# A change to a kernel

A Trainium2 kernel in raw Bass. Each change is traced through the code before it is run; then its result is given, and at the end why.

## The inputs

From the reference program:

~~~python
kernel_name = 'mk_seq_postln_d1_jaxref_r8_bd0da1'
_drawn_inputs = setup_inputs
def setup_inputs(seed: int=0):
    np.random.seed(seed)
    _w = jnp.asarray
    def _L0_attn_setup():
        import jax, jax.numpy as jnp
        import numpy as np
        B, T, D, H = (4, 256, 128, 16)
        HD = D // H
        EPS = 1e-05
        NEG = 10000000000.0
        key = jax.random.key(seed)
        k1, k2, k3 = jax.random.split(key, 3)
        return {'target': jax.random.normal(k1, (B, T, D), dtype=jnp.float32), 'w_qkv': jax.random.normal(k2, (D, 3 * D), dtype=jnp.float32) * 0.02, 'w_proj': jax.random.normal(k3, (D, D), dtype=jnp.float32) * (0.02 / np.sqrt(24.0)), 'b_proj': jnp.zeros((D,), dtype=jnp.float32), 'ln_gamma': jnp.ones((D,), dtype=jnp.float32), 'ln_beta': jnp.zeros((D,), dtype=jnp.float32)}
    _L0_attn_in = _L0_attn_setup()
    def _L0_ffn_setup():
        import jax, jax.numpy as jnp
        import numpy as np
        B, S, D, E, F = (2, 128, 128, 14, 256)
        key = jax.random.key(seed)
        k0, k1, k2, k3 = jax.random.split(key, 4)
        h = jax.random.normal(k0, (B, S, D), jnp.float32)
        gate_w = jax.random.normal(k1, (E, D), jnp.float32) * 0.02
        w1 = jax.random.normal(k2, (E, D, F), jnp.float32) * (1.0 / np.sqrt(D).astype(np.float32))
        b1 = jnp.zeros((E, F), jnp.float32)
        w2 = jax.random.normal(k3, (E, F, D), jnp.float32) * (1.0 / np.sqrt(F).astype(np.float32))
        b2 = jnp.zeros((E, D), jnp.float32)
        return {'h': h, 'gate_w': gate_w, 'w1': w1, 'b1': b1, 'w2': w2, 'b2': b2}
    _L0_ffn_in = _L0_ffn_setup()
    _d = {'L0_attn_target': _L0_attn_in['target'], 'L0_attn_w_qkv': _L0_attn_in['w_qkv'], 'L0_attn_w_proj': _L0_attn_in['w_proj'], 'L0_attn_b_proj': _L0_attn_in['b_proj'], 'L0_attn_ln_gamma': _L0_attn_in['ln_gamma'], 'L0_attn_ln_beta': _L0_attn_in['ln_beta'], 'L0_ffn_gate_w': _L0_ffn_in['gate_w'], 'L0_ffn_w1': _L0_ffn_in['w1'], 'L0_ffn_b1': _L0_ffn_in['b1'], 'L0_ffn_w2': _L0_ffn_in['w2'], 'L0_ffn_b2': _L0_ffn_in['b2']}
    _x0 = _d['L0_attn_target']
    _d['L0_attn_target'] = jax.random.normal(jax.random.fold_in(jax.random.key(seed), 1), (16, 256, 128), dtype=_x0.dtype)
    del _x0
    return _d
def setup_inputs(seed=0):
    import zlib
    import numpy as np
    out = dict(_drawn_inputs(seed))
    spreads = {'L0_attn_b_proj': (0.0, 0.1),
     'L0_attn_ln_gamma': (1.0, 0.2),
     'L0_attn_ln_beta': (0.0, 0.1),
     'L0_ffn_b1': (0.0, 0.349),
     'L0_ffn_b2': (0.0, 0.1)}
    factors = {'L0_attn_w_qkv': 8.0, 'L0_attn_w_proj': 8.0}
    for name, (base, spread) in spreads.items():
        noise = np.random.default_rng([zlib.crc32(name.encode()), seed]).standard_normal(out[name].shape)
        drawn = base * np.exp(spread * noise) if base else spread * noise
        out[name] = jnp.asarray(drawn.astype(out[name].dtype))
    for name, factor in factors.items():
        out[name] = (out[name] * factor).astype(out[name].dtype)
    return out
~~~

## The kernel

This version passes the check below. Parts that the changes do not touch are left out, as marked.

~~~python
from contextlib import ExitStack
import concourse.bass as bass
from concourse import mybir
F32 = mybir.dt.float32
BF16 = mybir.dt.bfloat16
U32 = mybir.dt.uint32
I32 = mybir.dt.int32
ALU = mybir.AluOpType
ACT = mybir.ActivationFunctionType
X = mybir.AxisListType.X
P = 128
H = 16
EPS = 1e-5
NEG = -1e30
def after(eng, sem, count):
    if not isinstance(count, int) or count > 0:
        eng.wait_ge(sem, count)
def transformer_layer(nc, x, w_qkv, w_proj, b_proj, ln_gamma, ln_beta, gate_w, w1, b1, w2, b2, out):
    B, T, D = x.shape
    E, _, F = w1.shape
    HD = D // H
    SCALE = float(HD) ** -0.5
    TT = T // P
    NT = B * TT
# ... lines 25 to 27 left out
    assert D == P and T == 2 * P and H * HD == P
    N = B * T
    REGION = N + P
# ... lines 31 to 36 stand in the diff
        return not isinstance(s, int) or 0 <= s < TILES
    sorted_rows = nc.dram_tensor("sorted_rows", (E * REGION + P, ROW), F32, kind="Internal").ap()
    results = nc.dram_tensor("results", (2 * N, D), F32, kind="Internal").ap()
    x_tiles = x.rearrange("b (i p) d -> b p i d", p=P)
    out_chunks = out.rearrange("(c b) (i p) d -> c p (b i) d", b=2, p=P)
    with ExitStack() as ctx:
        def sb(name, shape, dt=F32):
            return ctx.enter_context(nc.sbuf_tensor(name, shape, dt))
        def ps(name, shape, dt=F32):
            return ctx.enter_context(nc.psum_tensor(name, shape, dt))
        def sem(name):
            return ctx.enter_context(nc.semaphore(name))
# ... lines 49 to 63 left out
        bias2 = sb("bias2", [P, E * D])
        earlier = sb("earlier", [P, P], BF16)
        ones_bf = sb("ones_bf", [P, P], BF16)
        region_at = sb("region_at", [P, E])
# ... lines 68 to 74 stand in the diff
        part_h = sb("part_h", [P, 2, T], BF16)
        part_m = sb("part_m", [P, 2, T], BF16)
        part_l = sb("part_l", [P, 2, T], BF16)
# ... lines 78 to 104 left out
        x2_all = sb("x2_all", [P, B, TT * D])
# ... lines 106 to 113 left out
        seen = sb("seen", [P, E], BF16)
# ... lines 115 to 118 left out
        pad_row = sb("pad_row", [P, E], I32)
        rounded = sb("rounded", [P, E], I32)
        tiles_i = sb("tiles_i", [P, E], I32)
        tiles = sb("tiles", [P, E])
        ones_e = sb("ones_e", [P, E])
        tiles_end = sb("tiles_end", [P, E])
        ended = sb("ended", [P, E])
        skip = sb("skip", [P, E])
        skipped = sb("skipped", [P, E])
# ... lines 128 to 134 stand in the diff
        exp2 = sb("exp2", [P, NT])
        esum = sb("esum", [P, NT])
        wgt = sb("wgt", [P, NT, 2])
        rows = sb("rows", [P, XR, ROW])
# ... lines 139 to 149 stand in the diff
        rstd3 = sb("rstd3", [P, CH])
        S = [ps(f"S{i}", [P, 1024]) for i in range(2)]
        M = [ps(f"M{i}", [P, 512]) for i in range(2)]
        O = ps("O", [P, 512])
        G = ps("G", [P, 512])
        G_bf = G[:, :].bitcast(BF16)
# ... lines 156 to 214 left out
        numbered = sem("numbered")
        iotas = sem("iotas")
        chosen_done = sem("chosen_done")
        both_done = sem("both_done")
        seen_done = sem("seen_done")
# ... lines 220 to 223 left out
        scattered = [sem(f"scattered{i}") for i in range(3)]
        counts_ready = sem("counts_ready")
        table = sem("table")
# ... lines 227 to 233 stand in the diff
        rows_turned = sem("rows_turned")
        rows_copied = sem("rows_copied")
# ... lines 236 to 241 stand in the diff
        h_ready = sem("h_ready")
# ... lines 243 to 254 stand in the diff
                body(t, t % 3, t // 3)
            with eng.Fori(0, (LAST - FIRST) // 3) as i:
                for k in range(3):
                    body(i * 3 + (FIRST + k), (FIRST + k) % 3, i + (FIRST + k) // 3)
            for t in range(LAST, B + 5):
                body(t, t % 3, t // 3)
        def run_tiles(eng, body):
            for s in range(XR):
                body(s, s % XR, s // XR)
            with eng.Fori(0, TILES // XR - 1) as i:
                for k in range(XR):
# ... lines 266 to 271 stand in the diff
            if p % 2:
                M_UNITS.append((0, 2 * p - 2, 4))
# ... lines 274 to 278 left out
        def wait_apart(eng, sem, count, *more):
            if not isinstance(count, int):
                count = eng.to_reg(count)
            elif count <= 0:
                return
# ... lines 284 to 289 stand in the diff
            sp.dma_start(wqk_raw[:, :], w_qkv).then_inc(weights_in, 16)
            sp.dma_start(gate_raw[:, :], gate_w).then_inc(weights_in, 16)
            sp.dma_start(wproj[:, :], w_proj).then_inc(weights_in, 16)
            for to, row in ((bproj_all, b_proj), (gamma_all, ln_gamma), (beta_all, ln_beta)):
                sp.dma_start(to[:, :], row.rearrange("(o d) -> o d", o=1).broadcast_to([P, D])).then_inc(weights_in, 16)
            def body(t, r, lap):
                if on(t):
                    after(sp, xT_ready, t - 2)
                    sp.dma_start(xin[:, r], x_tiles[t]).then_inc(x_in[r], 16)
                if on(t - 2):
                    after(sp, residuals, 2 * (t - 4))
                    sp.dma_start(xres[:, (r - 2) % 3], x_tiles[t - 2]).then_inc(xres_in[(r - 2) % 3], 16)
                if on(t):
                    stepped = t + 1 if isinstance(t, int) else sp.to_reg(t + 1)
                    after(sp, s_ready, NP * (t - 2))
                    for done, parts in (
                        (h_split, ((q_stack, part_h, 0, (0, 1, 3)), (k_stack, part_h, 1, (0, 2, 4)))),
                        (m_split, ((q_stack, part_m, 0, (2, 5)), (k_stack, part_m, 1, (1, 5)))),
                        (l_split, ((q_stack, part_l, 0, (4,)), (k_stack, part_l, 1, (3,)))),
                    ):
                        sp.wait_ge(done, stepped)
                        if done is h_split and isinstance(t, int) and t == 0:
                            sp.wait_ge(consts_p, 3)
                        for stack, part, which, places in parts:
                            for n in places:
                                sp.dma_start(stack[HD * n:HD * n + HD, r], part[:, which]).then_inc(stacked, 16)
# ... lines 316 to 351 stand in the diff
            pool.memset(causal_neg[:, :], 0.0).then_inc(consts, 1)
            pool.memset(minus_half[:, :], -0.5).then_inc(consts, 1)
# ... lines 354 to 359 left out
            pool.memset(v_aug[:, :, :, :, HD:HD + 1], 1.0).then_inc(consts, 1)
            pool.wait_ge(consts, 7)
# ... lines 362 to 375 stand in the diff
                for u in range(NP):
                    s, n = s_unit(t, u)
                    if on(s):
                        wait_apart(pool, exp_done, NP * s + n + 1)
                        for at, step in ((0, T), (2 * T, P)):
                            diag = probs[:, n, at:at + 2 * step].rearrange("p (h q) -> p h q", h=2)[:, :, 0:P]
                            last = pool.affine_select(out=diag, in_=diag, compare_op=ALU.is_ge, fill=0.0, base=0,
                                                      pattern=[[0, 2], [1, P]], channel_multiplier=-1)
                        last.then_inc(masked, 1)
                    if u == 0 and on(t - 4):
                        pool.wait_ge(var_done, t - 3)
                        pool.tensor_tensor(rstd[:, :], var_eps[:, :], minus_half[:, 0:TT], ALU.pow).then_inc(rstd_done, 1)
                    if u == 1 and on(t - 4):
                        pool.wait_ge(yn_done, t - 3)
                        pool.tensor_tensor(yg[:, :, :], yn[:, :, :], gamma_all[:, None, :].broadcast_to([P, TT, D]),
                                           ALU.mult).then_inc(yg_done, 1)
                        pool.wait_ge(yg_done, t - 3)
                        pool.tensor_tensor(ys[:, :, :], yg[:, :, :], x_beta[:, :, :], ALU.add).then_inc(ys_done, 1)
                    if u == 3 and on(t):
                        after(pool, stacked, 16 * 12 * t)
                        pool.wait_ge(m_split, t + 1)
                        pool.tensor_tensor(part_l[:, :, :], rest[:, :, :], part_m[:, :, :], ALU.subtract).then_inc(l_split, 1)
                    if u == 3 and on(t - 4):
                        pool.wait_ge(var2_done, t - 3)
                        pool.tensor_tensor(rstd2[:, :], var_eps2[:, :], minus_half[:, 0:TT], ALU.pow).then_inc(rstd2_done, 1)
                    if u == 4 and on(t - 3):
                        pool.wait_ge(xres_in[r], 16 * lap)
                        after(pool, y_ready, t - 3)
                        xr = xres[:, (r - 3) % 3]
                        pool.tensor_tensor(x_bproj[:, :, :], xr, bproj_all[:, None, :].broadcast_to([P, TT, D]),
                                           ALU.add).then_inc(residuals, 1)
                        after(pool, ys_done, t - 3)
                        pool.tensor_tensor(x_beta[:, :, :], xr, beta_all[:, None, :].broadcast_to([P, TT, D]),
                                           ALU.add).then_inc(residuals, 1)
                    if u in (1, 3, 5, 6) and on(t - 5):
                        n = (1, 3, 5, 6).index(u)
# ... lines 412 to 417 stand in the diff
            def send(s, q, turn):
# ... lines 419 to 430 stand in the diff
            act.dma_start(by_expert[:, :, 0:F], w1.rearrange("e d f -> d e f")).then_inc(experts_in, 16)
            act.dma_start(layer2[:, :].rearrange("p (e c d) -> p e c d", e=E, c=FC),
# ... lines 433 to 436 left out
            act.dma_start(bias2[:, :], b2.rearrange("(o e) d -> o (e d)", o=1).broadcast_to([P, E * D])).then_inc(experts_in, 16)
            act.wait_ge(consts, 8)
            def body(t, r, lap):
                for u in range(NP):
                    s, n = s_unit(t, u)
                    if on(s):
                        act.wait_ge(s_ready, NP * s + n + 1)
                        after(act, pv_done, 4 * s - 4 + n // 2 + 1)
                        act.activation(probs[:, n], S[n % 2][:, 0:3 * T], ACT.Exp, scale=SCALE).then_inc(exp_done, 1)
                    if u == 1 and on(t):
                        act.wait_ge(xT_ready, t + 1)
                        act.copy(xT[:, r], G[:, 0:T]).then_inc(xT_copied, 1)
                    if u == 2 and on(t):
                        act.wait_ge(qk_ready, t + 1)
                        after(act, stacked, 16 * 12 * t)
                        act.copy(part_h[:, :, :], G[:, :].rearrange("p (w q) -> p w q", w=2)).then_inc(h_split, 1)
# ... lines 453 to 459 left out
                    if u == 3 and on(t):
                        act.wait_ge(v_ready, t + 1)
                        act.copy(v_aug[:, r, :, :, 0:HD],
                                 G[:, 0:T].rearrange("p (i h d) -> p i h d", i=TT, h=H)).then_inc(v_copied, 1)
                    if u == 5 and on(t - 4):
                        act.wait_ge(x2T_ready, t - 3)
                        act.copy(x2T[:, (r - 4) % 3], G[:, 0:T]).then_inc(x2T_copied, 1)
                        act.wait_ge(x2_done, t - 3)
                        act.copy(x2[:, (r - 4) % 3, 1, :, 0:D], x2[:, (r - 4) % 3, 0, :, 0:D]).then_inc(x2_twice, 1)
                    if u == 6 and on(t - 3):
                        act.wait_ge(on_turned, t - 2)
                        act.copy(heads_n_t[:, :], G[:, 0:T]).then_inc(on_copied, 1)
                    if u == 6 and on(t - 4):
                        act.copy(x2_all[:, t - 4].rearrange("p (i d) -> p i d", i=TT), x2[:, (r - 4) % 3, 0, :, 0:D]).then_inc(x2_kept, 1)
# ... lines 474 to 484 left out
            def layers(s, q, turn):
                if is_tile(s):
                    act.wait_ge(rows_turned, s + 1)
                    after(act, h_ready, 2 * s - 2)
                    act.copy(rows_t[:, q % 2], (G, O)[q % 2][:, 0:P]).then_inc(rows_copied, 1)
                if is_tile(s - 1):
                    after(act, layer2_done, s - 2)
                    for f in range(FC):
                        act.wait_ge(h_ready, FC * (s - 1) + f + 1)
# ... lines 494 to 505 stand in the diff
            dve.memset(k_stack[SHIFT:P, :], 1.0).then_inc(consts_p, 1)
            dve.memset(ones_bf[:, :], 1.0).then_inc(numbered, 1)
            dve.memset(ones_e[:, :], 1.0).then_inc(numbered, 1)
            dve.memset(seen[:, :], 0.0).then_inc(seen_done, 1)
# ... lines 510 to 515 stand in the diff
            dve.wait_ge(iotas, 4)
            dve.tensor_copy(tile_no[:, :], tile_no_i[:, :]).then_inc(numbered, 1)
            dve.wait_ge(gate_turned, 1)
            dve.tensor_copy(gate_t[:, :], G[:, 0:E]).then_inc(consts_v, 1)
            def body(t, r, lap):
                for u in range(NP):
                    if u == 0 and on(t - 5):
                        dve.wait_ge(rank_ready, t - 4)
                        dve.tensor_tensor(row_of[:, :, :], G[:, 0:TT * E].rearrange("p (i e) -> p i e", i=TT),
                                          region_at[:, None, :].broadcast_to([P, TT, E]), ALU.add).then_inc(rank_read, 1)
                        dve.tensor_tensor(seen[:, :], seen[:, :], both[:, 0], ALU.add).then_inc(row_done, 1)
                        dve.wait_ge(rank_read, t - 4)
                        for i in range(TT):
                            dve.tensor_tensor(row_chosen[:, 2 * i:2 * i + 2], chosen[:, i],
                                              row_of[:, i, None, :].broadcast_to([P, 2, E]), ALU.mult).then_inc(row_done, 1)
                        dve.wait_ge(row_done, (TT + 2) * (t - 5) + TT + 1)
                        dve.tensor_reduce(row_f[:, :], row_chosen[:, :, :], X, ALU.add).then_inc(row_done, 1)
                        dve.tensor_tensor(seen[:, :], seen[:, :], both[:, 1], ALU.add).then_inc(seen_done, 1)
# ... lines 534 to 539 stand in the diff
                            dve.bn_stats(stats[:, i], y[:, i]).then_inc(stats_done, 1)
                        for i in range(TT):
# ... lines 542 to 544 left out
                        dve.tensor_scalar(var_eps[:, :], moments[:, :, 1], EPS, None, ALU.add).then_inc(var_done, 1)
                    if u < NM // 2 and on(t - 1):
                        for i in (2 * u, 2 * u + 1):
                            half, h0, nh = M_UNITS[i]
# ... lines 549 to 551 left out
                            dve.tensor_reduce(row_max[:, (r - 1) % 3, h0:h0 + nh, half],
                                              M[i % 2][:, :].rearrange("p (h k) -> p h k", h=nh), X, ALU.max).then_inc(m_reduced, 1)
# ... lines 554 to 564 left out
                    if u == 2 and on(t - 4):
                        dve.wait_ge(ys_done, t - 3)
                        for i in range(TT):
                            dve.bn_stats(stats2[:, i], ys[:, i]).then_inc(stats2_done, 1)
# ... lines 569 to 572 left out
                        dve.tensor_scalar(var_eps2[:, :], moments2[:, :, 1], EPS, None, ALU.add).then_inc(var2_done, 1)
# ... lines 574 to 592 left out
                    if u == 6 and on(t - 1):
# ... lines 594 to 598 left out
                        dve.scalar_tensor_tensor(out=shift[:, b, 1], in0=row_max[:, b], scalar=-1.0, in1=shift[:, b, 0],
                                                 op0=ALU.mult, op1=ALU.subtract).then_inc(shift_made, 1)
                    if u == 7 and on(t - 4):
# ... lines 602 to 604 left out
                        dve.tensor_copy(logits[:, (r - 4) % 3], G[:, T:T + TT * E].rearrange("p (i e) -> p i e", i=TT)).then_inc(logits_done, 1)
# ... lines 606 to 615 left out
                        for k in range(2):
                            dve.tensor_tensor(chosen[:, :, k], top_i_f[:, :, k, None].broadcast_to([P, TT, E]),
                                              expert_no[:, None, :].broadcast_to([P, TT, E]), ALU.is_equal).then_inc(chosen_done, 1)
                        dve.wait_ge(chosen_done, 2 * (t - 3))
                        dve.tensor_tensor(both[:, :, :], chosen[:, :, 0], chosen[:, :, 1], ALU.add).then_inc(both_done, 1)
                    if u == 7 and on(t - 3):
# ... lines 622 to 624 left out
                        dve.tensor_tensor(y[:, :, :], G[:, 0:T].rearrange("p (i d) -> p i d", i=TT), x_bproj[:, :, :],
                                          ALU.add).then_inc(y_ready, 1)
            run(dve, body)
            dve.wait_ge(top_kept, 2 * B)
# ... lines 629 to 631 left out
            dve.tensor_scalar(esum[:, :], exp2[:, :], 1.0, None, ALU.add).then_inc(wt, 1)
            dve.wait_ge(wt, 1)
# ... lines 634 to 641 stand in the diff
            wait_apart(dve, table, 2)
# ... lines 643 to 649 stand in the diff
            dve.tensor_tensor(skipped[:, :], ended[:, :], skip[:, :], ALU.mult).then_inc(table, 1)
            dve.tensor_reduce(n_ended[:, :], ended[:, :], X, ALU.add).then_inc(table, 1)
            dve.wait_ge(table, 8)
# ... lines 653 to 707 stand in the diff
            pe.wait_ge(weights_in, 96)
            pe.transpose(G[:, 0:E], gate_raw[:, :], ident[0:E, 0:E]).then_inc(gate_turned, 1)
            pe.wait_ge(consts_v, 2)
            def scores(t, r, s, n):
                after(pe, exp_done, NP * s + n - 1)
# ... lines 713 to 724 left out
            def maxima(t, r, i):
                half, h0, nh = M_UNITS[i]
# ... lines 727 to 738 left out
            def values(t, r, s, k):
# ... lines 740 to 745 left out
                at = (k % 2) * T
# ... lines 747 to 756 left out
            def body(t, r, lap):
                for u in range(NP):
# ... lines 759 to 761 left out
                    if u == 0 and on(t - 5):
                        pe.wait_ge(both_done, t - 4)
                        pe.wait_ge(seen_done, t - 4)
                        if on(t - 4):
                            pe.wait_ge(y_ready, t - 3)
                        for i in range(TT):
                            rank = G[:, i * E:i * E + E]
                            pe.matmul(rank, earlier[:, :], both[:, i], start=True, stop=False, skip_group_check=True)
                            for j in range(i):
                                pe.matmul(rank, ones_bf[:, :], both[:, j], start=False, stop=False, skip_group_check=True)
                            last = pe.matmul(rank, ones_bf[:, :], seen[:, :], start=False, stop=True, skip_group_check=True)
# ... lines 773 to 778 stand in the diff
                        elif on(t - 2):
                            pe.wait_ge(shift_copied, t - 1)
# ... lines 781 to 783 left out
                        for i in range(TT):
                            last = pe.transpose(G[:, i * P:i * P + P], xin[:, r, i], ident[:, :])
# ... lines 786 to 803 left out
                    if u in (4, 5) and on(t - 3):
# ... lines 805 to 810 left out
                        after(pe, o_normed, 2 * (t - 3) + i)
                        for k in range(4):
                            last = pe.transpose(G[:, k * P:k * P + P], heads_t[:, k, i * P:i * P + P], ident[:, :])
# ... lines 814 to 819 stand in the diff
                            pe.wait_ge(y_ready, t - 3)
                        for i in range(TT):
                            last = pe.transpose(G[:, i * P:i * P + P], x2[:, (r - 4) % 3, 0, i, 0:D], ident[:, :])
                        last.then_inc(x2T_ready, 1)
                    if u == 6 and on(t - 4):
                        pe.wait_ge(x2T_copied, t - 3)
                        for i in range(TT):
                            last = pe.matmul(G[:, T + i * E:T + i * E + E], x2T[:, (r - 4) % 3, i * P:i * P + P], gate_t[:, :],
# ... lines 828 to 854 left out
            run(pe, body)
            pe.wait_ge(seen_done, B + 1)
            pe.wait_ge(rank_read, B)
            pe.matmul(G[:, 0:E], ones_bf[:, :], seen[:, :], start=True, stop=True).then_inc(counts_ready, 1)
            pe.wait_ge(tile_f_done, 2)
# ... lines 860 to 870 stand in the diff
                    after(pe, rows_copied, s - 1)
                    pe.transpose((G, O)[q % 2][:, 0:P], rows[:, q, 0:D], ident[:, :]).then_inc(rows_turned, 1)
                if is_tile(s - 1):
                    pe.wait_ge(rows_copied, s)
                    pe.wait_ge(layer_now, s)
                    after(pe, gelu_done, FC * (s - 2))
                    for f in range(FC):
# ... lines 878 to 884 stand in the diff
                        last = pe.matmul(M[q % 2][:, 0:D], hT[:, q % 2, f], layer2[:, bass.ds(e * F + f * P, D)],
                                         start=(f == 0), stop=(f == FC - 1))
# ... lines 887 to 890 left out
_OUTS = [((16, 256, 128), 'float32')]
def kernel(**inputs):
# ... lines 893 to 907 left out
    got = tuple(r.results[0][f"out_{i}_dram"] for i in range(len(_OUTS)))
    return got[0]
~~~

## The check

Each version is built for the chip and then run in the instruction-level simulator with its race detector on. The run must end, and the outputs must be finite and agree with the reference within bounds. A version can fail by a data race, a semaphore race, a deadlock, NaN or inf, wrong values, a read of memory that it has not written, or a refusal by the build. The simulator fills memory that was never written with NaN and refuses most reads of bytes that still belong to an earlier tile.

## Change 1, to the kernel above

~~~diff
--- before.py
+++ after.py
@@ -31,6 +31,11 @@
     ROW = D + 1
     XR = 6
     TILES = -(-(2 * N // P + E - 1) // XR) * XR
+    PADS = TT + 1
+    EXPERT_BITS = 4
+    BLOCK_BITS = 10
+    assert E <= 1 << EXPERT_BITS and EXPERT_BITS * XR <= 24
+    assert REGION % P == 0 and E * (REGION // P) < 1 << BLOCK_BITS and XR % 2 == 0
     def on(s):
         return not isinstance(s, int) or 0 <= s < B
     def is_tile(s):
@@ -68,7 +73,9 @@
         tile_no = sb("tile_no", [P, 1])
         tile_no_i = sb("tile_no_i", [P, 1], I32)
         place = sb("place", [P, B, TT, 2], U32)
-        pad = sb("pad", [P, ROW])
+        pad = sb("pad", [P, PADS, ROW])
+        expert_unit = sb("expert_unit", [1, XR])
+        block_unit = sb("block_unit", [1, 2])
         xin = sb("xin", [P, 3, TT, D])
         xres = sb("xres", [P, 3, TT, D])
         xT = sb("xT", [P, 3, T])
@@ -128,7 +135,12 @@
         n_ended = sb("n_ended", [P, 1])
         n_skipped = sb("n_skipped", [P, 1])
         tile_f = sb("tile_f", [P, 2])
-        tile_i = sb("tile_i", [1, 2, P], I32)
+        expert_part = sb("expert_part", [1, TILES])
+        block_part = sb("block_part", [1, TILES])
+        expert_sum = sb("expert_sum", [1, TILES // XR])
+        block_sum = sb("block_sum", [1, TILES // 2])
+        expert_word = sb("expert_word", [1, TILES // XR], I32)
+        block_word = sb("block_word", [1, TILES // 2], I32)
         CH = 2 * TT
         NCH = NT // CH
         diff = sb("diff", [P, NT])
@@ -139,11 +151,13 @@
         rows_t = sb("rows_t", [P, 2, P])
         now1 = sb("now1", [P, 3, F + FC])
         hT = sb("hT", [P, 2, FC, P])
-        y_rows = sb("y_rows", [P, XR, D])
+        y_rows = sb("y_rows", [P, XR, ROW])
         late = q_stack[:, :, :, :].rearrange("p r h q -> p (r h q)").bitcast(F32)
         got = late[:, 0:4 * CH * D].rearrange("p (c k i d) -> p c k i d", c=2, k=2, d=D)
-        first, acc, summed, clipped, x3, fin = (
-            late[:, (4 + n) * CH * D:(5 + n) * CH * D].rearrange("p (i d) -> p i d", d=D) for n in range(6))
+        first, acc, clipped = (
+            late[:, (4 + n) * CH * D:(5 + n) * CH * D].rearrange("p (i d) -> p i d", d=D) for n in range(3))
+        x3, fin = (late[:, (7 + 2 * n) * CH * D:(9 + 2 * n) * CH * D].rearrange("p (c i d) -> p c i d", c=2, d=D)
+                   for n in range(2))
         stats3 = sb("stats3", [P, CH, 6])
         moments3 = sb("moments3", [P, CH, 2])
         var_eps3 = sb("var_eps3", [P, CH])
@@ -227,7 +241,9 @@
         pad_rows_done = sem("pad_rows_done")
         tile_f_done = sem("tile_f_done")
         tile_turned = sem("tile_turned")
-        tile_i_done = sem("tile_i_done")
+        tile_parts = sem("tile_parts")
+        tile_sums = sem("tile_sums")
+        words_done = sem("words_done")
         padded = sem("padded")
         rows_in = [sem(f"rows_in{i}") for i in range(XR)]
         sent = [sem(f"sent{i}") for i in range(XR)]
@@ -236,6 +252,11 @@
         layer_now = sem("layer_now")
         got_in = [sem(f"got_in{i}") for i in range(2)]
         first_done = sem("first_done")
+        acc_done = sem("acc_done")
+        clipped_done = sem("clipped_done")
+        x3_done = sem("x3_done")
+        stats3_done = sem("stats3_done")
+        ids_copied = sem("ids_copied")
         diff_done = sem("diff_done")
         exp2_done = sem("exp2_done")
         wt = sem("wt")
@@ -243,12 +264,11 @@
         gelu_done = sem("gelu_done")
         y_biased = sem("y_biased")
         layer2_done = sem("layer2_done")
-        moe = sem("moe")
         moe_aggr = sem("moe_aggr")
         moe_var = sem("moe_var")
         moe_rstd = sem("moe_rstd")
         fin_done = sem("fin_done")
-        out_sent = sem("out_sent")
+        out_sent = [sem(f"out_sent{i}") for i in range(2)]
         FIRST, LAST = 5, 5 + (B - 5) // 3 * 3
         def run(eng, body):
             for t in range(FIRST):
@@ -266,6 +286,18 @@
                     body(i * XR + (XR + k), k, i + 1)
             for s in range(TILES, TILES + 2):
                 body(s, s % XR, s // XR)
+        def run_chunks(eng, load, add_up, finish):
+            def body(c, half):
+                for stage, lag in ((load, 0), (add_up, 1), (finish, 2)):
+                    if stage and (not isinstance(c, int) or 0 <= c - lag < NCH):
+                        stage(c - lag, (half - lag) % 2)
+            for c in range(2):
+                body(c, c)
+            with eng.Fori(0, NCH // 2 - 1) as i:
+                for half in range(2):
+                    body(i * 2 + (2 + half), half)
+            for c in range(NCH, NCH + 2):
+                body(c, c % 2)
         M_UNITS = []
         for p in range(NP):
             M_UNITS.append((1, 2 * p, 2))
@@ -284,6 +316,10 @@
             eng.wait_ge(weights_in, 96)
             for s in (sem, *more):
                 eng.wait_ge(s, count)
+        def experts_of(eng, turn):
+            return eng.value_load(expert_word[0:1, bass.ds(turn, 1)], min_val=0, max_val=(1 << EXPERT_BITS * XR) - 1)
+        def expert(word, q):
+            return ((word >> EXPERT_BITS * q) & ((1 << EXPERT_BITS) - 1)).with_bounds(min_val=0, max_val=E - 1)
         block = ctx.enter_context(nc.Block())
         @block.sync
         def _(sp):
@@ -316,36 +352,35 @@
                 if on(t - 1):
                     sp.wait_ge(shift_copied, t)
                     sp.dma_start(q_stack[SHIFT:SHIFT + 2, (r - 1) % 3], shift_t[:, (r - 1) % 3]).then_inc(shifted, 16)
+                if isinstance(t, int) and t == B + 3:
+                    sp.dma_start(sorted_rows[bass.ds(E * REGION, P)], pad[:, 0]).then_inc(padded, 16)
+                    sp.wait_ge(pad_rows_done, 1)
+                    for e in range(E):
+                        at = sp.value_load(pad_row[0:1, e:e + 1], min_val=0, max_val=E * REGION - PADS * P)
+                        sp.dma_start(sorted_rows[bass.ds(at, PADS * P)].rearrange("(p j) d -> p j d", j=PADS),
+                                     pad[:, :, :]).then_inc(padded, 16)
+            sp.wait_ge(iotas, 6)
             run(sp, body)
-            sp.wait_ge(iotas, 6)
-            sp.dma_start(sorted_rows[bass.ds(E * REGION, P)], pad[:, :]).then_inc(padded, 16)
-            sp.wait_ge(pad_rows_done, 1)
-            with sp.Fori(0, E) as e:
-                at = sp.value_load(pad_row[0:1, bass.ds(e, 1)], min_val=0, max_val=E * REGION)
-                sp.dma_start(sorted_rows[bass.ds(at, P)], pad[:, :]).then_inc(padded, 16)
-            sp.wait_ge(tile_i_done, 1)
-            sp.wait_ge(padded, 16 * (E + 1))
             for i in range(3):
                 sp.wait_ge(scattered[i], 16 * 2 * TT * len(range(i, B, 3)))
+            sp.wait_ge(words_done, 2)
+            blocks = [0]
             def load_rows(s, q, turn):
                 if is_tile(s):
-                    at = sp.value_load(tile_i[0:1, 1, bass.ds(s, 1)], min_val=0, max_val=E * REGION)
-                    after(sp, sent[q], 16 * turn)
-                    sp.dma_start(rows[:, q], sorted_rows[bass.ds(at, P)]).then_inc(rows_in[q], 16)
+                    if q % 2 == 0:
+                        blocks[0] = sp.value_load(block_word[0:1, bass.ds(turn * (XR // 2) + q // 2, 1)], min_val=0,
+                                                  max_val=(1 << 2 * BLOCK_BITS) - 1)
+                    n = (blocks[0] >> BLOCK_BITS * (q % 2)) & ((1 << BLOCK_BITS) - 1)
+                    n = n.with_bounds(min_val=0, max_val=E * (REGION // P))
+                    wait_apart(sp, rows_turned, s - XR + 1, ids_copied)
+                    sp.dma_start(rows[:, q], sorted_rows[bass.ds(n * P, P)]).then_inc(rows_in[q], 16)
             run_tiles(sp, load_rows)
-            for q in range(XR):
-                sp.wait_ge(sent[q], 16 * (TILES // XR))
-            by_chunk = results.rearrange("(k c i p) d -> c k p i d", k=2, p=P, i=CH)
-            for c in range(NCH):
-                after(sp, moe, 5 * (c - 2) + 1)
-                for k in range(2):
-                    sp.dma_start(got[:, c % 2, k], by_chunk[c, k]).then_inc(got_in[c % 2], 16)
-                if c > 0:
-                    sp.wait_ge(fin_done, c)
-                    sp.dma_start(out_chunks[c - 1], fin[:, :, :]).then_inc(out_sent, 16)
-            sp.wait_ge(fin_done, NCH)
-            sp.dma_start(out_chunks[NCH - 1], fin[:, :, :]).then_inc(out_sent, 16)
-            sp.wait_ge(out_sent, 16 * NCH)
+            def store(c, half):
+                wait_apart(sp, fin_done, c + 1)
+                sp.dma_start(out_chunks[c], fin[:, half]).then_inc(out_sent[half], 16)
+            run_chunks(sp, None, None, store)
+            for half in range(2):
+                sp.wait_ge(out_sent[half], 16 * (NCH // 2))
         @block.gpsimd
         def _(pool):
             pool.memset(ident[:, :], 0.0).then_inc(consts, 1)
@@ -362,14 +397,14 @@
             pool.tensor_copy(ident_bf[:, :], ident[:, :]).then_inc(consts, 1)
             pool.memset(k_stack[0:SHIFT, :, :, :].rearrange("p r h q -> p (r h q)").bitcast(U32), 0).then_inc(consts_p, 1)
             pool.memset(earlier[:, :], 1.0).then_inc(iotas, 1)
-            pool.memset(pad[:, :], 0.0).then_inc(iotas, 1)
+            pool.memset(pad[:, :, :], 0.0).then_inc(iotas, 1)
             pool.iota(place[:, :, :, :].rearrange("p b i k -> p (b i) k"), pattern=[[P, NT], [N, 2]], base=0,
                       channel_multiplier=1).then_inc(iotas, 1)
             pool.iota(tile_no_i[:, :], pattern=[[0, 1]], base=0, channel_multiplier=1).then_inc(iotas, 1)
             pool.wait_ge(iotas, 4)
             pool.affine_select(out=earlier[:, :], in_=earlier[:, :], compare_op=ALU.is_gt, fill=0.0, base=0,
                                pattern=[[1, P]], channel_multiplier=-1).then_inc(iotas, 1)
-            pool.memset(pad[:, D:ROW].bitcast(U32), 2 * N).then_inc(iotas, 1)
+            pool.memset(pad[:, :, D:ROW].bitcast(U32), 2 * N).then_inc(iotas, 1)
             pool.wait_ge(consts_p, 3)
             pool.wait_ge(weights_in, 96)
             def body(t, r, lap):
@@ -412,6 +447,8 @@
                         q = (r - 5) % 3
                         if n == 0:
                             wait_apart(pool, placed, t - 4, x2_twice, row_ready)
+                            if isinstance(t, int) and t == B + 4:
+                                pool.wait_ge(padded, 16 * (E + 1))
                         pool.indirect_dma_start(sorted_rows, bass.IndirectOffsetOnAxis(
                             ap=row_no[:, q * 2 * TT + n:q * 2 * TT + n + 1], axis=0), x2[:, q, n % 2, n // 2], None).then_inc(scattered[q], 16)
             run(pool, body)
@@ -419,12 +456,18 @@
                 if is_tile(s - 2):
                     q = (q - 2) % XR
                     wait_apart(pool, y_biased, s - 1)
-                    pool.indirect_dma_start(results, bass.IndirectOffsetOnAxis(ap=rows[:, q, D:ROW].bitcast(U32), axis=0),
-                                            y_rows[:, q], None, bounds_check=2 * N - 1, oob_is_err=False).then_inc(sent[q], 16)
+                    pool.indirect_dma_start(results, bass.IndirectOffsetOnAxis(ap=y_rows[:, q, D:ROW].bitcast(U32), axis=0),
+                                            y_rows[:, q, 0:D], None, bounds_check=2 * N - 1, oob_is_err=False).then_inc(sent[q], 16)
             run_tiles(pool, send)
-            for c in range(NCH):
+            def add_up(c, half):
+                pool.wait_ge(clipped_done, c + 1)
+                after(pool, fin_done, c - 1)
+                pool.tensor_tensor(x3[:, half], clipped[:, :, :],
+                                   x2_all[:, bass.ts(c, 2), :].rearrange("p b (i d) -> p (b i) d", d=D), ALU.add).then_inc(x3_done, 1)
+            def finish(c, half):
                 pool.wait_ge(moe_var, c + 1)
                 pool.tensor_tensor(rstd3[:, :], var_eps3[:, :], minus_half[:, :], ALU.pow).then_inc(moe_rstd, 1)
+            run_chunks(pool, None, add_up, finish)
         @block.scalar
         def _(act):
             by_expert = layer1[:, :].rearrange("p (e n) -> p e n", e=E)
@@ -494,12 +537,14 @@
                         act.activation(hT[:, (q - 1) % 2, f], hidden[(q - 1) % 2 * FC + f], ACT.Gelu,
                                        bias=now1[:, (q - 1) % 3, F + f:F + f + 1]).then_inc(gelu_done, 1)
             run_tiles(act, layers)
-            for c in range(NCH):
-                act.wait_ge(got_in[c % 2], 32 * (c // 2 + 1))
-                after(act, moe, 5 * (c - 1) + 1)
-                for i in range(CH):
-                    last = act.activation(first[:, i], got[:, c % 2, 0, i], ACT.Copy, scale=wgt[:, CH * c + i, 0:1])
-                last.then_inc(first_done, 1)
+            for q in range(XR):
+                act.wait_ge(sent[q], 16 * (TILES // XR))
+            by_chunk = results.rearrange("(k c i p) d -> c k p i d", k=2, p=P, i=CH)
+            def load(c, half):
+                after(act, acc_done, c - 1)
+                for k in range(2):
+                    act.dma_start(got[:, half, k], by_chunk[c, k]).then_inc(got_in[half], 16)
+            run_chunks(act, load, None, None)
         @block.vector
         def _(dve):
             dve.memset(q_stack[:, :, :, :].rearrange("p r h q -> p (r h q)").bitcast(U32), 0).then_inc(consts_p, 1)
@@ -510,6 +555,10 @@
             for e in range(E):
                 dve.memset(expert_no[:, e:e + 1], float(e)).then_inc(numbered, 1)
                 dve.memset(region_at[:, e:e + 1], float(e * REGION)).then_inc(numbered, 1)
+            for q in range(XR):
+                dve.memset(expert_unit[:, q:q + 1], float(1 << EXPERT_BITS * q)).then_inc(numbered, 1)
+            for q in range(2):
+                dve.memset(block_unit[:, q:q + 1], float(1 << BLOCK_BITS * q)).then_inc(numbered, 1)
             dve.wait_ge(weights_in, 96)
             dve.tensor_copy(wqk[:, :, :].rearrange("p w (d h) -> p w d h", d=HD),
                             wqk_raw[:, 0:2 * D].rearrange("p (w h d) -> p w d h", w=2, h=H)).then_inc(consts_v, 1)
@@ -534,6 +583,9 @@
                         wait_apart(dve, row_done, (TT + 2) * (t - 4))
                         q = (r - 5) % 3
                         dve.tensor_copy(row_no[:, q * 2 * TT:(q + 1) * 2 * TT], row_f[:, :]).then_inc(row_ready, 1)
+                    if u == 1 and isinstance(t, int) and t == B + 3:
+                        dve.wait_ge(counts_ready, 1)
+                        dve.tensor_tensor(pad_row[:, :], G[:, 0:E], region_at[:, :], ALU.add).then_inc(pad_rows_done, 1)
                     if u == 0 and on(t - 4):
                         dve.wait_ge(y_ready, t - 3)
                         for i in range(TT):
@@ -634,8 +686,7 @@
             dve.reciprocal(wgt[:, :, 0], esum[:, :]).then_inc(wt, 1)
             dve.wait_ge(wt, 2)
             dve.tensor_tensor(wgt[:, :, 1], wgt[:, :, 0], exp2[:, :], ALU.mult).then_inc(wt, 1)
-            dve.wait_ge(counts_ready, 1)
-            dve.tensor_tensor(pad_row[:, :], G[:, 0:E], region_at[:, :], ALU.add).then_inc(pad_rows_done, 1)
+            dve.wait_ge(counts_ready, 2)
             dve.tensor_scalar(rounded[:, :], G[:, 0:E], float(P - 1), None, ALU.add).then_inc(table, 1)
             dve.wait_ge(table, 1)
             dve.tensor_scalar(tiles_i[:, :], rounded[:, :], P.bit_length() - 1, None, ALU.arith_shift_right).then_inc(table, 1)
@@ -643,7 +694,7 @@
             dve.tensor_copy(tiles[:, :], tiles_i[:, :]).then_inc(table, 1)
             dve.wait_ge(table, 3)
             dve.tensor_tensor_scan(tiles_end[:, :], ones_e[:, :], tiles[:, :], 0.0, ALU.mult, ALU.add).then_inc(table, 1)
-            dve.tensor_scalar(skip[:, :], tiles[:, :], -float(P), float(REGION), ALU.mult, ALU.add).then_inc(table, 1)
+            dve.tensor_scalar(skip[:, :], tiles[:, :], -1.0, float(REGION // P), ALU.mult, ALU.add).then_inc(table, 1)
             dve.wait_ge(table, 5)
             dve.tensor_scalar(ended[:, :], tiles_end[:, :], tile_no[:, 0:1], None, ALU.is_le).then_inc(table, 1)
             dve.wait_ge(table, 6)
@@ -653,55 +704,78 @@
             dve.tensor_reduce(n_skipped[:, :], skipped[:, :], X, ALU.add).then_inc(table, 1)
             dve.tensor_scalar(tile_f[:, 0:1], n_ended[:, :], float(E - 1), None, ALU.min).then_inc(tile_f_done, 1)
             dve.wait_ge(table, 9)
-            dve.scalar_tensor_tensor(out=tile_f[:, 1:2], in0=tile_no[:, :], scalar=float(P), in1=n_skipped[:, :],
-                                     op0=ALU.mult, op1=ALU.add).then_inc(tile_f_done, 1)
+            dve.tensor_tensor(tile_f[:, 1:2], tile_no[:, :], n_skipped[:, :], ALU.add).then_inc(tile_f_done, 1)
             dve.wait_ge(tile_turned, 1)
-            dve.tensor_scalar(tile_i[:, :, :], G[0:1, 0:2 * P].rearrange("p (w t) -> p w t", w=2), float(E * REGION), None,
-                              ALU.min).then_inc(tile_i_done, 1)
-            dve.wait_ge(tile_i_done, 1)
+            dve.tensor_tensor(expert_part[:, :].rearrange("p (i q) -> p i q", q=XR),
+                              G[0:1, 0:TILES].rearrange("p (i q) -> p i q", q=XR),
+                              expert_unit[:, None, :].broadcast_to([1, TILES // XR, XR]), ALU.mult).then_inc(tile_parts, 1)
+            dve.scalar_tensor_tensor(out=block_part[:, :].rearrange("p (i q) -> p i q", q=2),
+                                     in0=G[0:1, P:P + TILES].rearrange("p (i q) -> p i q", q=2), scalar=float(E * (REGION // P)),
+                                     in1=block_unit[:, None, :].broadcast_to([1, TILES // 2, 2]),
+                                     op0=ALU.min, op1=ALU.mult).then_inc(tile_parts, 1)
+            dve.wait_ge(tile_parts, 2)
+            dve.tensor_reduce(expert_sum[:, :], expert_part[:, :].rearrange("p (i q) -> p i q", q=XR), X, ALU.add).then_inc(tile_sums, 1)
+            dve.tensor_reduce(block_sum[:, :], block_part[:, :].rearrange("p (i q) -> p i q", q=2), X, ALU.add).then_inc(tile_sums, 1)
+            dve.wait_ge(tile_sums, 2)
+            dve.tensor_copy(expert_word[:, :], expert_sum[:, :]).then_inc(words_done, 1)
+            dve.tensor_copy(block_word[:, :], block_sum[:, :]).then_inc(words_done, 1)
+            dve.wait_ge(words_done, 2)
             dve.wait_ge(experts_in, 80)
+            word = [0, 0]
             def layers(s, q, turn):
                 if is_tile(s):
-                    e = dve.value_load(tile_i[0:1, 0, bass.ds(s, 1)], min_val=0, max_val=E - 1)
+                    if q == 0:
+                        if not isinstance(s, int) or s > 0:
+                            word[0] = experts_of(dve, turn - 1)
+                        word[1] = experts_of(dve, turn)
+                    e = expert(word[1], q)
                     after(dve, gelu_done, FC * (s - 2))
                     dve.tensor_copy(now1[:, q % 3], layer1[:, bass.ds(e * (F + FC), F + FC)]).then_inc(layer_now, 1)
                 if is_tile(s - 2):
-                    e = dve.value_load(tile_i[0:1, 0, bass.ds(s - 2, 1)], min_val=0, max_val=E - 1)
+                    if q == 0 and not is_tile(s):
+                        word[0] = experts_of(dve, turn - 1)
+                    e = expert(word[0 if q < 2 else 1], (q - 2) % XR)
+                    before = turn - (1 if q < 2 else 0)
+                    slot = (q - 2) % XR
+                    after(dve, sent[slot], 16 * before)
                     dve.wait_ge(layer2_done, s - 1)
-                    before = turn - (1 if q < 2 else 0)
-                    after(dve, sent[(q - 2) % XR], 16 * before)
-                    dve.tensor_tensor(y_rows[:, (q - 2) % XR], M[q % 2][:, 0:D], bias2[:, bass.ds(e * D, D)],
+                    dve.tensor_copy(y_rows[:, slot, D:ROW].bitcast(U32), rows[:, slot, D:ROW].bitcast(U32)).then_inc(ids_copied, 1)
+                    dve.tensor_tensor(y_rows[:, slot, 0:D], M[q % 2][:, 0:D], bias2[:, bass.ds(e * D, D)],
                                       ALU.add).then_inc(y_biased, 1)
             run_tiles(dve, layers)
-            for c in range(NCH):
+            def add_up(c, half):
+                x2c = x2_all[:, bass.ts(c, 2), :].rearrange("p b (i d) -> p (b i) d", d=D)
+                dve.wait_ge(got_in[half], 16 * (c - half) + 32)
+                for i in range(CH):
+                    last = dve.scalar_tensor_tensor(out=first[:, i], in0=got[:, half, 0, i], scalar=wgt[:, CH * c + i, 0:1],
+                                                    in1=x2c[:, i], op0=ALU.mult, op1=ALU.add)
+                last.then_inc(first_done, 1)
                 dve.wait_ge(first_done, c + 1)
-                x2c = x2_all[:, 2 * c:2 * c + 2, :].rearrange("p b (i d) -> p (b i) d", d=D)
                 for i in range(CH):
-                    last = dve.scalar_tensor_tensor(out=acc[:, i], in0=got[:, c % 2, 1, i], scalar=wgt[:, CH * c + i, 1:2],
+                    last = dve.scalar_tensor_tensor(out=acc[:, i], in0=got[:, half, 1, i], scalar=wgt[:, CH * c + i, 1:2],
                                                     in1=first[:, i], op0=ALU.mult, op1=ALU.add)
-                last.then_inc(moe, 1)
-                dve.wait_ge(moe, 5 * c + 1)
-                dve.tensor_tensor(summed[:, :, :], acc[:, :, :], x2c, ALU.add).then_inc(moe, 1)
-                dve.wait_ge(moe, 5 * c + 2)
-                dve.tensor_scalar(clipped[:, :, :], summed[:, :, :], 100.0, -100.0, ALU.min, ALU.max).then_inc(moe, 1)
-                dve.wait_ge(moe, 5 * c + 3)
-                dve.tensor_tensor(x3[:, :, :], clipped[:, :, :], x2c, ALU.add).then_inc(moe, 1)
-                dve.wait_ge(moe, 5 * c + 4)
+                last.then_inc(acc_done, 1)
+                dve.wait_ge(acc_done, c + 1)
+                after(dve, x3_done, c)
+                dve.tensor_scalar(clipped[:, :, :], acc[:, :, :], 100.0, -100.0, ALU.min, ALU.max).then_inc(clipped_done, 1)
+            def finish(c, half):
+                dve.wait_ge(x3_done, c + 1)
                 for i in range(CH):
-                    last = dve.bn_stats(stats3[:, i], x3[:, i])
-                last.then_inc(moe, 1)
-                dve.wait_ge(moe, 5 * c + 5)
+                    last = dve.bn_stats(stats3[:, i], x3[:, half, i])
+                last.then_inc(stats3_done, 1)
+                wait_apart(dve, stats3_done, c + 1)
                 for i in range(CH):
                     last = dve.bn_aggr(moments3[:, i], stats3[:, i])
                 last.then_inc(moe_aggr, 1)
                 dve.wait_ge(moe_aggr, c + 1)
                 dve.tensor_scalar(var_eps3[:, :], moments3[:, :, 1], EPS, None, ALU.add).then_inc(moe_var, 1)
                 dve.wait_ge(moe_rstd, c + 1)
-                after(dve, out_sent, 16 * c)
+                after(dve, out_sent[half], 8 * (c - half))
                 for i in range(CH):
-                    last = dve.tensor_scalar(fin[:, i], x3[:, i], moments3[:, i, 0:1], rstd3[:, i:i + 1],
+                    last = dve.tensor_scalar(fin[:, half, i], x3[:, half, i], moments3[:, i, 0:1], rstd3[:, i:i + 1],
                                              ALU.subtract, ALU.mult)
                 last.then_inc(fin_done, 1)
+            run_chunks(dve, None, add_up, finish)
         @block.tensor
         def _(pe):
             pe.wait_ge(consts, 8)
@@ -773,6 +847,9 @@
                         last.then_inc(rank_ready, 1)
                     if u == 1 and on(t - 5):
                         pe.wait_ge(rank_read, t - 4)
+                    if u == 1 and isinstance(t, int) and t == B + 3:
+                        pe.wait_ge(seen_done, B)
+                        pe.matmul(G[:, 0:E], ones_bf[:, :], seen[:, :], start=True, stop=True).then_inc(counts_ready, 1)
                     if u == 1 and on(t):
                         if on(t - 4):
                             pe.wait_ge(y_ready, t - 3)
@@ -814,6 +891,8 @@
                         last.then_inc(o_turned, 1)
                     if u == 5 and on(t - 4):
                         pe.wait_ge(x2_done, t - 3)
+                        if isinstance(t, int) and t == B + 3:
+                            pe.wait_ge(pad_rows_done, 1)
                         if on(t - 3):
                             pe.wait_ge(o_normed, 2 * (t - 2))
                         else:
@@ -860,11 +939,12 @@
             for w in range(2):
                 last = pe.transpose(G[0:1, w * P:w * P + P], tile_f[:, w:w + 1], ident[:, :])
             last.then_inc(tile_turned, 1)
-            pe.wait_ge(tile_i_done, 1)
+            pe.wait_ge(words_done, 2)
             pe.wait_ge(experts_in, 80)
             pe.wait_ge(o_copied, 2 * B)
             pe.wait_ge(exp_done, NP * B)
             pe.wait_ge(m_reduced, NM * B)
+            word = [0]
             def layers(s, q, turn):
                 if is_tile(s):
                     pe.wait_ge(rows_in[q], 16 * (turn + 1))
@@ -878,7 +958,9 @@
                         pe.matmul(hidden[(q - 1) % 2 * FC + f], now1[:, (q - 1) % 3, f * P:f * P + P], rows_t[:, (q - 1) % 2],
                                   start=True, stop=True).then_inc(h_ready, 1)
                 if is_tile(s - 2):
-                    e = pe.value_load(tile_i[0:1, 0, bass.ds(s - 2, 1)], min_val=0, max_val=E - 1)
+                    if q in (0, 2):
+                        word[0] = experts_of(pe, turn - (1 if q < 2 else 0))
+                    e = expert(word[0], (q - 2) % XR)
                     pe.wait_ge(gelu_done, FC * (s - 1))
                     after(pe, y_biased, s - 3)
                     for f in range(FC):
~~~

### Trace

1. Hunks, in order.
- Constants PADS=3, EXPERT_BITS=4, BLOCK_BITS=10; `pad` becomes [P,3,129]; new `expert_unit`, `block_unit`.
- `tile_i` is replaced by parts, sums and words; `y_rows` gains an id column; `late` is recut; `fin` and `x3` get two halves.
- Semaphores: `tile_i_done`, `moe` go; `out_sent` splits; several are added. New helpers: `run_chunks`, `experts_of`, `expert`.
- SP: pads move to t=B+3; packed block words; new reuse waits on `rows`; stores in a loop.
- Pool: wait on `padded`; ids from `y_rows`; `x3` and `rstd3` in the chunk loop.
- ACT: loads `got`, no longer scales it.
- DVE: early `pad_row`, packing, id copy, chunk arithmetic. PE: early count into G, two new waits, packed experts.

2. Sizes. B=16, T=256, TT=2, NT=32, N=4096, REGION=4224=33·128, E=14. TILES = ceil(77/6)·6 = 78. Expert words: 13; block words: 39. The largest expert word is 13·(1+16+…+16^5), below 2^24. Blocks stop at 462, and 462·1024+462 is below 2^20. All are exact in fp32, which the Trainium skill's VectorE page bounds at 2^24. The asserts hold.

3. Does the early padding cover the right rows? At t=19, `seen` holds batches 0..14: `seen_done` is 1 from the memset plus 15, and PE waits `seen_done, B` = 16. The last batch adds at most 256 rows to an expert. From final count c', a tile reads fewer than 128 further rows, so c'+127 ≤ c+383, inside the 384 rows padded. The upper edge is 3840+384 = 4224, exactly one region. Scatters of batches up to 14 go below c, so they miss the pads. Batch 15 goes above c, and Pool waits `padded, 16 * (E + 1)` = 240 at t=20 before its first scatter; fifteen pad DMAs give 240. WAW is closed.

4. Can the early count disturb G? PE at t=19, u=1 has waited `rank_read` 15, so DVE has finished with batch 14's ranks. The rank matmuls themselves followed `both_done` and `y_ready` 16. DVE then reads G for `pad_row`. The next printed G write of that trip is the x2 transpose at u=5, which waits `pad_rows_done, 1`; u=1 to u=4 blocks with on(19) or on(16) are off. The next update of `seen` needs `rank_ready` 16, which PE issues later, at t=20. Closed both ways.

5. Deadlock there? DVE supplies `rank_read` 15 and `seen_done` 16 in u=0, before its own u=1 wait for `counts_ready` 1. SP has nothing else at t=19. `sp.wait_ge(iotas, 6)` now precedes `run`, but Pool makes all six before `pool.wait_ge(consts_p, 3)` and its run. No cycle. The final count gives `counts_ready` 2, which DVE awaits.

6. Table values. For expert e, `n_skipped` sums 33−tiles over ended experts, so s+n_skipped = 33e + offset. Past the end it is s+462−total ≥ 462 and `ALU.min` gives 462, times 128 = E·REGION, the pad block. `expert_part` and `block_part` each take one PSUM input, G, and one SBUF input, legal for VectorE. Parts, sums and words are separated by `tile_parts`, `tile_sums` and `words_done`.

7. Who writes `expert_unit` and `block_unit`? DVE memsets before the run, incrementing `numbered`. No wait on `numbered` is printed. The new increments precede `tile_no`'s copy on the same FIFO engine, and many later DVE completions (`wt`, `table`) are awaited before the units or `tile_no` are read. The order holds without a wait on `numbered`.

8. Words in the tile loop, DVE. s=0: `word[1]`=word 0. s=2: uses `word[1]`, field 0. s=6: `word[0]`=word 0, `word[1]`=word 1; field 4 of word 0 is tile 4. s=7: field 5. Middle trips repeat this with reloads at k=0. s=78: not a tile, loads word 12, field 4 = tile 76; s=79: field 5 = tile 77. PE reloads at q=0 (turn−1) and q=2 (turn), giving the same tiles. SP loads word 3·turn+q/2 at even q, and the odd q shifts by 10. Indices reach 38. All agree.

9. May `rows[:, q]` be reloaded before its id has been sent? The old wait on `sent[q]` is gone. At s=6 SP waits `rows_turned` ≥ 1 and `ids_copied` ≥ 1: PE and DVE, the only readers left, have finished tile 0. Pool now reads ids from `y_rows`. DVE copies the id after `sent[slot]` ≥ 16·before (s=8: q=2, turn 1, 16; s=6: slot 4, before 0) and after `layer2_done`, whose chain includes `rows_in`. The id copy precedes the `y_biased` increment on a strict FIFO queue, so Pool sees both. Each `sent` slot has one DMA in flight at a time.

10. SP no longer waits `padded` itself. The last scatters were issued after Pool's wait, and SP waits all `scattered`; transitive order remains.

11. `late`: q_stack gives 3·16·256 bf16 = 6144 fp32. got 0..2048, first/acc/clipped to 3584, x3 to 4608, fin to 5632. It fits without overlap. ACT loads only after all `sent` reach 208, which follows PE's last use of q_stack.

12. Chunk loop, NCH=8. Loads: body 0..7; additions lag one, finishes lag two; the tail 8 and 9 does addition 7, finishes 6 and 7. `got_in[half]` targets: c=0 and 1: 32; c=2 and 3: 64; c=7: 128. ACT reuses a half after `acc_done` ≥ c−1, when chunk c−2 has been read. `out_sent[half]`: c=2 and 3 need 16, c=7 needs 48; the ending waits 64. All match.

13. Chunk hazards. `clipped` waits `x3_done` ≥ c, so Pool's read is over. Pool's `x3[:, half]` waits `fin_done` ≥ c−1, ending chunk c−2. `acc` for c follows `first_done`, a DVE completion behind `clipped` of c−1 in FIFO order. `rstd3` is rewritten after `moe_var` c+1, issued behind the earlier `fin`. Cycle test: Pool does add(k), then finish(k−1); DVE does add(k) needing x3(k−1), then finish(k−1) needing Pool's finish(k−1), which needs only `moe_var` k. No cycle.

14. Arithmetic: first = w0·got0+x2, acc adds w1·got1, so acc equals the old `summed`. Clip and the second x2 follow as before, with rounding differences only. Pool touches only SBUF.

15. Dynamic operands: `wgt[:, CH * c + i, 0:1]` is a [P,1] pointer scalar at a register offset, and `.with_bounds` on shifted values is new. The Trainium skill does not say whether a register may place a pointer scalar; no printed line refuses it. SBUF grows by about 2 KiB, semaphores by about ten.

16. Forecast: no fault was reached. The riskiest new access is padding before the last scatters, closed by `pool.wait_ge(padded, 16 * (E + 1))` and the 384-row span. What remains is a builder refusal of the dynamic scalar operand, which no line shows, so a pass is expected.

Verdict before the run: it passes the check (chance of passing: 80 in 100).

### Result

The version passed the check.

## Why change 1 passed

A near version read memory that it had not written, or went out of bounds:

~~~text
RuntimeError: Attempt to read data for sbuf tensor rows (id: 100) accessed memory that's uninitialized
~~~

From that version to this one:

~~~diff
--- before.py
+++ after.py
@@ -739,6 +739,6 @@
                     slot = (q - 2) % XR
                     after(dve, sent[slot], 16 * before)
+                    dve.wait_ge(layer2_done, s - 1)
                     dve.tensor_copy(y_rows[:, slot, D:ROW].bitcast(U32), rows[:, slot, D:ROW].bitcast(U32)).then_inc(ids_copied, 1)
-                    dve.wait_ge(layer2_done, s - 1)
                     dve.tensor_tensor(y_rows[:, slot, 0:D], M[q % 2][:, 0:D], bias2[:, bass.ds(e * D, D)],
                                       ALU.add).then_inc(y_biased, 1)
~~~

The easiest place to break is the id copy that lets `rows` be reloaded early. DVE reads `rows[:, slot, D:ROW]`, which SP fills by a DMA counted on `rows_in[q]`; DVE itself never waits on `rows_in`. At s=2 the order reaches DVE only through a chain: PE waits `rows_in[q]` before its transpose, `rows_turned` lets ACT copy, `rows_copied` lets PE run the first layer, `gelu_done` lets it run the second, which ends in `layer2_done`. `dve.wait_ge(layer2_done, s - 1)` in front of the copy is therefore what orders the DMA before the read there.

In the near version that wait stands after the copy. At s=2 the waits left in front, `gelu_done` at `FC * (s - 2)` and `sent[slot]` at `16 * before`, ask for 0 and 0, so DVE may read slot 0 before its first load has landed. The message names exactly that tensor, `rows`, as uninitialized. The trip is likely s=2; the message does not give it.

The rule, that a DMA's data has landed only once its full completion count has been waited for, is in the Trainium skill's DMA page. The reload side is held by `wait_apart(sp, rows_turned, s - XR + 1, ids_copied)`.

On a chip. No chip run of this version is shown, and a pass in the simulator leaves that open.

The trace in hindsight. Step 9 decided it: it tied the id copy to `layer2_done`, "whose chain includes `rows_in`", and the near version's failure confirms that this wait carries the read. Step 16 named another place, the padding, as the riskiest.

Step 9 holds in "PE and DVE, the only readers left": no reader was left out among the printed lines, and the s=6 count of 1 and 1 is right only because each semaphore rises once per tile, which holds.

Recounted: 78 tiles, 240 for `padded`, 384 rows, 5632 of 6144 fp32 and the `out_sent` ends of 64 agree. Step 7 leaned on later waits, not on `numbered`. The pass settles step 15's doubt about the build accepting the dynamic scalar and `.with_bounds`. Step 15's sizes are too high: with `tile_i` gone, the printed tensors grow by about 1.1 KiB per partition before any padding, and with `tile_i_done` and `moe` gone the semaphores grow by seven.

To carry over. When a copy is added that lets a DMA-filled buffer be reused earlier, check that the copying engine has, before the copy, a wait whose chain includes that DMA's full completion count.
